# Graph layer: edge MLP, mean by destination, node MLP, layer norm

A Trainium2 kernel in Tile, and a series of changes to it. Each change is traced through the code, then its result is given.

The kernel builds two node tables from x, one for sources (`atab`) and one for destinations (`btab`, three bf16 terms, most of it made during the main loop), and finds for each tile of 128 edges the window of destinations that it covers. The main loop then takes groups of 512 edges: GpSimd gathers source rows, PE adds the destination rows through one-hot matmuls into a PSUM tile `ph`, ScalarE applies the ReLU into `h1`, and PE and DVE form the second layer in `h2s`. Later steps sum `h2s` by destination on PE, copy and turn the sums, and add them to windows of `acc`, after which `node_stage` runs the node MLP and the layer norm in pieces. PE, ScalarE and DVE follow the order of the code under `manual_schedule`, while Tile sets the waits between engines and hands out slots, with `ph` in pool p1 and all other PSUM tiles of the loop from `bank()` in p2. A conditional block at the end repeats groups whose windows were too narrow.

## The inputs

The reference program's inputs, by name, type and shape:

~~~text
x: float32 [6250, 128]
src: int32 [100000]
dst: int32 [100000]
L0_gnn_Wm1: float32 [256, 256]
L0_gnn_bm1: float32 [256]
L0_gnn_Wm2: float32 [256, 256]
L0_gnn_bm2: float32 [256]
L0_gnn_Wm3: float32 [256, 128]
L0_gnn_bm3: float32 [128]
L0_gnn_Wn1: float32 [256, 256]
L0_gnn_bn1: float32 [256]
L0_gnn_Wn2: float32 [256, 128]
L0_gnn_bn2: float32 [128]
~~~

## The kernel

This version passes the check below.

~~~python
import math
from contextlib import ExitStack
import concourse.bass as bass
import concourse.tile as tile
from concourse import mybir
from concourse.bass import ds
from concourse.masks import make_identity
from concourse._compat import with_exitstack
F32 = mybir.dt.float32
BF16 = mybir.dt.bfloat16
I32 = mybir.dt.int32
AF = mybir.ActivationFunctionType
ALU = mybir.AluOpType
AX = mybir.AxisListType
ENG = mybir.EngineType
PSUM = bass.MemoryType.PSUM
DRAM = bass.MemoryType.DRAM
P = 128
EPS = 1e-5
NONE = 16384
WN = 32
WB = 21
LATE = 6
HALVES = 54 - LATE
PAIRS = 80 - LATE
XS = 1
B_FIRST = 4
B_EARLY = 8
B_FROM = 10
@with_exitstack
def kernel_body(
    ctx: ExitStack,
    tc: tile.TileContext,
    x: bass.AP,
    src: bass.AP,
    dst: bass.AP,
    wm1: bass.AP,
    bm1: bass.AP,
    wm2: bass.AP,
    bm2: bass.AP,
    wm3: bass.AP,
    bm3: bass.AP,
    wn1: bass.AP,
    bn1: bass.AP,
    wn2: bass.AP,
    bn2: bass.AP,
    out: bass.AP,
):
    nc = tc.nc
    N, D = x.shape
    E = src.shape[0]
    H = wm1.shape[1]
    HC = H // P
    GT = 4
    GE = GT * P
    HE = 2 * P
    NG = -(-E // GE)
    NGF = E // GE
    LAST = E - NGF * GE
    LT = -(-LAST // P)
    NT = -(-N // P)
    NTF = N // P
    NPAD = NT * P
    NQ = 2 * WN
    R = NG // 2
    assert D == P and HC == 2 and NG == NGF + 1 and NG == 2 * R and R <= P and NG % 4 == 0
    assert E % 16 == 0 and (N - 1) + N // 16 * WB + WB < NONE
    assert LT == 2 and N < NONE and GT * WN == P and NTF % 4 == 0 and NT == NTF + 1 and B_EARLY % 4 == 0
    assert N - 1 + WB + 1 <= NPAD and 3 * WB + 1 == NQ
    assert LATE % 2 == 0 and HALVES < PAIRS < R - LATE
    NACC = N + WN
    LE = LATE * 2 * GE
    GL = NG - 2 * LATE
    assert (E - LE) % 16 == 0 and GL % 4 == 0
    REGIONS = ((0, PAIRS, 2), (PAIRS, R - LATE, 1), (R - LATE, R, 2))
    wide_of = [n for r0, r1, n in REGIONS for _ in range(2 * (r1 - r0))]
    unit_at, units = [], 0
    for g in range(NG):
        unit_at.append(units)
        units += GT // wide_of[g]
    const = ctx.enter_context(tc.tile_pool(name="const", bufs=1))
    dram = ctx.enter_context(tc.tile_pool(name="dram", bufs=1, space=DRAM))
    srcT = const.tile([P, NG, GT], I32, name="srcT")
    srcX = const.tile([P, 2 * XS, GT], I32, name="srcX")
    srcP = const.tile([P, 4, GT], I32, name="srcP")
    dloc = const.tile([P, NG, GT], F32, name="dloc")
    starts_i = const.tile([WN + 1, NG * GT], I32, name="starts_i")
    tilei, uniti = starts_i[0:1], starts_i[WN:WN + 1]
    morei = const.tile([1, NG], I32, name="morei")
    again_i = const.tile([1, 1], I32, name="again_i")
    RT = 2 * GT
    least = const.tile([R, RT], F32, name="least")
    ints = const.tile([R, RT + 2], I32, name="ints")
    x_sb = const.tile([P, NT, D], F32, name="x_sb")
    xT = const.tile([P, NT * P], F32, name="xT")
    acc = const.tile([P, HC + 1, NACC], F32, name="acc")
    atab = dram.tile([NT * P, H], F32, name="atab")
    btab = dram.tile([NPAD, 3, H], BF16, name="btab")
    reltab = dram.tile([2, NG, HE], BF16, name="reltab")
    dpad = dram.tile([NG * GE], I32, name="dpad")
    basetab = dram.tile([NG * GT], F32, name="basetab")
    idle = const.tile([P, HE], BF16, name="idle")
    nc.vector.memset(idle, 0.0)
    ident = const.tile([P, P], F32, name="ident")
    make_identity(nc, ident)
    iota_n = const.tile([P, 1, WN], F32, name="iota_n")
    nc.gpsimd.iota(iota_n, pattern=[[0, 1], [1, WN]], base=0, channel_multiplier=0,
                   allow_small_or_imprecise_dtypes=True)
    iota_b = const.tile([P, 1, WN], F32, name="iota_b")
    nc.vector.tensor_copy(iota_b, iota_n)
    nc.vector.memset(iota_b[:, :, WB:], 4.0 * NONE)
    row_i = const.tile([P, 1], I32, name="row_i")
    nc.gpsimd.iota(row_i, pattern=[[0, 1]], base=0, channel_multiplier=1)
    in_pairs = const.tile([R, 1], F32, name="in_pairs")
    in_halves = const.tile([R, 1], F32, name="in_halves")
    late = const.tile([R, 1], F32, name="late")
    nc.vector.tensor_scalar(late, row_i[:R], float(R - LATE), None, op0=ALU.is_ge)
    for t, n in ((in_pairs, PAIRS), (in_halves, HALVES)):
        nc.vector.tensor_scalar(t, row_i[:R], float(n), None, op0=ALU.is_lt)
        nc.vector.tensor_add(t, t, late)
    NB = 2 * P
    pieces = [(max(n0, WN), min(n0 + NB, N)) for n0 in range(0, N, NB)] + [(0, WN)]
    def due_row(n1):
        u = math.sqrt(n1 / N)
        return math.ceil((u + 5.5 * math.sqrt(u * (1 - u) / E)) * E / (2 * GE))
    assert due_row(WN) > LATE
    due = [min(due_row(n1), R) - LATE for _, n1 in pieces[:-1]] + [R]
    ended = const.tile([R, 1], F32, name="ended")
    nc.vector.memset(ended, 0.0)
    made = const.tile([R, 1], F32, name="made")
    nc.vector.tensor_scalar(made, row_i[:R], float(P), float(-P - WB - 1), op0=ALU.mult, op1=ALU.add)
    nc.vector.tensor_scalar(made, made, float(B_FIRST * P - WB - 1), float(N - 1), op0=ALU.max, op1=ALU.min)
    p_i = const.tile([P, 1], I32, name="p_i")
    for h in range(2):
        nc.gpsimd.iota(p_i[h * NQ:(h + 1) * NQ, :], pattern=[[0, 1]], base=0, channel_multiplier=1)
    nc.vector.tensor_scalar(p_i, p_i, 43.0, None, op0=ALU.mult)
    nc.vector.tensor_scalar(p_i, p_i, 7, None, op0=ALU.logical_shift_right)
    iota_p = const.tile([P, 1], F32, name="iota_p")
    past = const.tile([P, 1], F32, name="past")
    nc.vector.tensor_copy(iota_p, p_i)
    nc.vector.tensor_scalar(past, iota_p, float(WB), 4.0 * NONE, op0=ALU.is_ge, op1=ALU.mult)
    nc.vector.tensor_add(iota_p, iota_p, past)
    row_of = const.tile([P, 1], F32, name="row_of")
    nc.vector.tensor_copy(row_of, row_i)
    for r in due:
        if r < R - LATE:
            nc.vector.scalar_tensor_tensor(ended, row_of[:R], float(r), ended, op0=ALU.is_ge, op1=ALU.add)
    nc.vector.tensor_scalar(ended, ended, float(NB), None, op0=ALU.mult)
    nc.vector.scalar_tensor_tensor(ended, late, 0.0, ended, op0=ALU.is_equal, op1=ALU.mult)
    eps = const.tile([P, 1], F32, name="eps")
    nc.vector.memset(eps, EPS)
    zero = const.tile([P, 1], F32, name="zero")
    nc.vector.memset(zero, 0.0)
    def load_rows(eng, t, edges):
        row = 2 * GE
        last = (E - LE) // row
        for r0, r1, e in ((0, last // 16 * 16, LE), (last // 16 * 16, last, LE + last // 16 * 16 * row), (R - LATE, R, 0)):
            eng.dma_start(t[r0:r1, :], edges[e:e + (r1 - r0) * row].rearrange("(r e) -> r e", e=row))
        eng.dma_start(t[last:last + 1, :E - LE - last * row], edges[LE + last * row:].rearrange("(r e) -> r e", r=1))
        assert last + 1 == R - LATE and 64 <= last
    w1 = const.tile([P, 2, H], F32, name="w1")
    w2 = const.tile([P, HC, H], F32, name="w2")
    w3 = const.tile([P, HC, D], F32, name="w3")
    b1 = const.tile([P, HC], F32, name="b1")
    b2 = const.tile([P, HC], F32, name="b2")
    nb2 = const.tile([P, 1, H], F32, name="nb2")
    b3 = const.tile([P, 1], F32, name="b3")
    b23 = const.tile([P, 1], F32, name="b23")
    bu1 = const.tile([P, HC], F32, name="bu1")
    wu1 = const.tile([P, 2, H], F32, name="wu1")
    wu2 = const.tile([P, HC, D], F32, name="wu2")
    bu2 = const.tile([P, 1, D], F32, name="bu2")
    x_flat = x_sb.rearrange("p t d -> p (t d)")
    NH = GT * (H + 1)
    h2s = [x_flat[:, k * NH:(k + 1) * NH].rearrange("p (j h) -> p j h", j=GT) for k in range(4)]
    SPARE = 4 * NH
    assert SPARE + 2 * 3 * H + 2 * H <= NT * P
    b_rows = x_flat[:, SPARE:SPARE + 2 * 3 * H].bitcast(BF16).rearrange("p (t c h) -> p t c h", t=4, c=3)
    b_rest = x_flat[:, SPARE + 2 * 3 * H:SPARE + 2 * 3 * H + 2 * H].rearrange("p (t h) -> p t h", t=2)
    assert 2 * 4 * NB <= NT * P - SPARE
    def node_part(k, at, n):
        at = SPARE + k % 2 * 4 * NB + at * NB
        return x_flat[:, at:at + n * NB]
    acc_flat = acc.rearrange("p c n -> p (c n)")
    def scratch(at, n, p=P):
        return acc_flat[:p, at:at + n]
    x_rows = [scratch(g * GE, GE).rearrange("p (j d) -> p j d", j=GT) for g in range(2 * XS)]
    x_turned = [scratch((2 * XS + k) * GE, GE) for k in range(2)]
    assert (XS + 1) * 2 * GE <= NACC
    AT = 2 * NACC
    dst_f = scratch(AT + 5 * 2 * GE, 2 * GE, R).rearrange("r (s e) -> r s e", s=2)
    BT = 2 * GE * (XS + 1)
    b_more, b_last = (scratch(BT + k * 2 * H, 2 * H).rearrange("p (t h) -> p t h", t=2) for k in range(2))
    b_next = scratch(BT + 4 * H, 2 * 3 * H).bitcast(BF16).rearrange("p (t c h) -> p t c h", t=4, c=3)
    assert BT + 10 * H <= NACC
    def b_term(t0, pbt, bt, rest, last):
        m = min(2, NT - t0)
        i = t0 % 4
        terms = bt[:, i:i + m]
        if not last:
            nc.scalar.copy(terms[:, :, 0], pbt[:, :m])
            nc.vector.tensor_sub(rest[:, :m], pbt[:, :m], terms[:, :, 0])
            return
        nc.scalar.copy(terms[:, :, 1], rest[:, :m])
        nc.vector.tensor_sub(terms[:, :, 2], rest[:, :m], terms[:, :, 1])
        if i + m == 4 or t0 + m == NT:
            n0 = (t0 - i) * P
            nc.sync.dma_start(btab[n0:n0 + (i + m) * P].rearrange("(p i) c h -> p i c h", p=P), bt[:, :i + m])
    def b_terms(t0, pbt, bt, rest):
        for last in (False, True):
            b_term(t0, pbt, bt, rest, last)
    def row_of_table(ap, n, k):
        return ap[:, :n * k].rearrange("o (r k) -> o r k", k=k)
    def first_rows():
        with nc.allow_non_contiguous_dma(reason="a few numbers a row"):
            nc.sync.dma_start(row_of_table(tilei, R, RT), ints[:, :RT])
    def more_rows():
        with nc.allow_non_contiguous_dma(reason="a few numbers a row"):
            u = 0
            for r0, r1, n in REGIONS:
                k = RT // n
                nc.sync.dma_start(row_of_table(uniti[:, u:], r1 - r0, k), ints[r0:r1, 0:RT:n])
                u += (r1 - r0) * k
            assert u == units
            nc.sync.dma_start(row_of_table(morei, R, 2), ints[:, RT:])
            nc.sync.dma_start(basetab.rearrange("(r k) -> r k", k=RT), least)
    edge = ExitStack()
    ld = edge.enter_context(tc.tile_pool(name="ld", bufs=4, side="right"))
    halves = [slice(h * NQ, (h + 1) * NQ) for h in range(2)]
    def places(q):
        rb = ld.tile([P, 4, HE], BF16, name="places", bufs=2)
        for h, half in enumerate(halves):
            rows = reltab[h, 4 * q:4 * q + 4].rearrange("(o g) e -> o g e", o=1)
            nc.sync.dma_start(rb[half], rows.to_broadcast([NQ, 4, HE]))
        return rb
    with tc.tile_pool(name="prep", bufs=1) as prep, tc.tile_pool(name="pp", bufs=3, space=PSUM) as pp, tc.tile_pool(
        name="pb", bufs=5, space=PSUM
    ) as pb:
        src_i, dst_i = (scratch(AT + k * 2 * GE, 2 * GE, R).bitcast(I32) for k in range(2))
        real, src_f, rel = (scratch(AT + k * 2 * GE, 2 * GE, R) for k in (2, 3, 4))
        assert AT + 6 * 2 * GE <= 3 * NACC
        tail = (E - LE) % (2 * GE)
        HEAD = 2 * XS * GT
        src_h = prep.tile([HEAD, P], I32, name="src_h")
        src_hf = prep.tile([HEAD, P], F32, name="src_hf")
        nc.vector.memset(src_i[64:, tail:], 0)
        nc.vector.memset(dst_i[64:, tail:], NONE)
        with tc.high_priority():
            nc.scalar.dma_start(w1, wm1.rearrange("(k p) h -> p k h", p=P))
            xb = x[:NTF * P, :].rearrange("(b p i) d -> p b i d", p=P, i=4)
            for i0 in (0, 2):
                nc.sync.dma_start(x_sb[:, i0:i0 + 2, :], xb[:, 0, i0:i0 + 2])
            nc.sync.dma_start(src_h, src[LE:LE + HEAD * P].rearrange("(c p) -> c p", p=P))
            nc.vector.tensor_copy(src_hf, src_h)
            t = 4
            for n in (4, 8, 8, 8, 8, 8):
                n = min(n, NTF - t)
                nc.sync.dma_start(x_sb[:, t:t + n, :].rearrange("p (b i) d -> p b i d", i=4),
                                  xb[:, t // 4:(t + n) // 4])
                t += n
                if t == 16:
                    load_rows(nc.sync, dst_i, dst)
                elif t == 32:
                    load_rows(nc.sync, src_i, src)
            assert t == NTF
            nc.sync.dma_start(x_sb[:N - NTF * P, NTF, :], x[NTF * P:, :])
        with nc.allow_non_contiguous_dma(reason="a bias, one value a partition"):
            nc.scalar.dma_start(b1, bm1.rearrange("(c p) -> p c", p=P))
        nc.sync.dma_start(nb2[:, 0, :], bm2.rearrange("(o h) -> o h", o=1).to_broadcast([P, H]))
        nc.sync.dma_start(w2, wm2.rearrange("(k p) h -> p k h", p=P))
        nc.vector.memset(xT[:, N:], 0.0)
        most = prep.tile([R, RT], F32, name="most")
        span_i = prep.tile([R, RT], I32, name="span_i")
        more = prep.tile([R, 2, RT], F32, name="more")
        offs = prep.tile([R, 2, RT], F32, name="offs")
        first_of = prep.tile([R, RT], F32, name="first_of")
        worst = prep.tile([R, 2, 2], F32, name="worst")
        def by_tile(ap):
            return ap.rearrange("r (k e) -> r k e", e=P)
        def index_work():
            nc.vector.tensor_reduce(least, by_tile(dst_i), AX.X, ALU.min)
            nc.vector.tensor_scalar(least, least, made, None, op0=ALU.min)
            yield
            nc.vector.scalar_tensor_tensor(real, dst_i, float(N), dst_i, op0=ALU.is_lt, op1=ALU.mult)
            yield
            nc.vector.tensor_reduce(most, by_tile(real), AX.X, ALU.max)
            yield
            nc.vector.tensor_tensor(most, most, least, op=ALU.max)
            nc.vector.tensor_sub(most, most, least)
            nc.vector.tensor_scalar(span_i, most, 5.0, 0.0, op0=ALU.subtract, op1=ALU.max)
            nc.vector.tensor_scalar(span_i, span_i, 4, None, op0=ALU.logical_shift_right)
            nc.vector.tensor_copy(more[:, 0], span_i)
            pair, unit = offs[:, 0], offs[:, 1]
            even = least.rearrange("r (k o) -> r k o", o=2)
            nc.vector.tensor_tensor(pair.rearrange("r (k o) -> r k o", o=2), even,
                                    even[:, :, :1].to_broadcast([R, GT, 2]), op=ALU.subtract)
            nc.vector.tensor_scalar(unit, pair, in_pairs, None, op0=ALU.mult)
            nc.vector.tensor_scalar(pair, pair, in_halves, None, op0=ALU.mult)
            nc.vector.tensor_sub(first_of, least, pair)
            yield
            nc.vector.tensor_tensor(by_tile(rel.bitcast(BF16)[:, :2 * GE]), by_tile(dst_i),
                                    first_of.rearrange("r (k o) -> r k o", o=1).to_broadcast([R, RT, P]),
                                    op=ALU.subtract)
            nc.sync.dma_start(reltab.rearrange("h (r s) e -> r s h e", s=2),
                              rel.bitcast(BF16)[:, :2 * GE].rearrange("r (s h e) -> r s h e", s=2, h=2))
            yield
            for s in range(2):
                nc.vector.tensor_copy(src_f[:, s * GE:(s + 1) * GE].rearrange("r (u h e) -> r u h e", u=GT, h=2),
                                      src_i[:, s * GE:(s + 1) * GE].rearrange("r (h u e) -> r u h e", h=2, u=GT))
            yield
            over = more[:, 1]
            nc.vector.tensor_add(over, most, unit)
            nc.vector.tensor_add(first_of, most, pair)
            nc.vector.scalar_tensor_tensor(over, over, float(WB - WN), first_of, op0=ALU.add, op1=ALU.max)
            nc.vector.tensor_scalar(over, over, float(WB - 1), None, op0=ALU.subtract)
            nc.vector.scalar_tensor_tensor(over, unit, -1.0, over, op0=ALU.mult, op1=ALU.max)
            nc.vector.scalar_tensor_tensor(over, pair, -1.0, over, op0=ALU.mult, op1=ALU.max)
            nc.vector.tensor_scalar(first_of, least, ended, -1.0, op0=ALU.subtract, op1=ALU.mult)
            nc.vector.tensor_tensor(over, over, first_of, op=ALU.max)
            nc.vector.scalar_tensor_tensor(first_of, most, 1.0 - WN, least, op0=ALU.add, op1=ALU.add)
            nc.vector.scalar_tensor_tensor(over, first_of, late, over, op0=ALU.mult, op1=ALU.max)
            nc.vector.tensor_reduce(worst, more.rearrange("r t (s j) -> r t s j", s=2), AX.X, ALU.max)
            nc.vector.tensor_scalar(worst[:, 1], worst[:, 1], 0.0, 1.0, op0=ALU.max, op1=ALU.min)
            nc.vector.tensor_copy(ints[:, :RT], least)
            nc.vector.scalar_tensor_tensor(ints[:, RT:], worst[:, 0], 1.0, worst[:, 1], op0=ALU.add, op1=ALU.mult)
            nc.vector.tensor_sub(unit, least, unit)
            nc.vector.scalar_tensor_tensor(unit.rearrange("r (s j) -> r s j", s=2),
                                           worst[:, 1].rearrange("r (s o) -> r s o", o=1).to_broadcast([R, 2, GT]),
                                           4.0 * NONE, unit.rearrange("r (s j) -> r s j", s=2),
                                           op0=ALU.mult, op1=ALU.add)
            yield
            nc.vector.tensor_tensor(by_tile(dst_f.rearrange("r s e -> r (s e)")), by_tile(dst_i),
                                    unit.rearrange("r (k o) -> r k o", o=1).to_broadcast([R, RT, P]),
                                    op=ALU.subtract)
        order = ExitStack()
        order.enter_context(tc.manual_schedule(engines={ENG.PE}))
        turns = ExitStack()
        turns.enter_context(tc.manual_schedule(engines={ENG.Activation, ENG.DVE}))
        BLOCKS = -(-NT // 4)
        a_rows = [scratch(NACC + k * GT * H, GT * H).rearrange("p (i h) -> p i h", i=GT) for k in range(NACC // (GT * H))]
        def heads():
            ph = pp.tile([P, HEAD], F32, name="ph", tag="pp")
            nc.tensor.transpose(ph, src_hf, ident[:HEAD, :HEAD])
            nc.vector.tensor_copy(srcX.rearrange("p g j -> p (g j)"), ph)
            for g in range(2 * XS):
                for j in range(GT):
                    nc.gpsimd.indirect_dma_start(
                        out=x_rows[g][:, j, :], out_offset=None, in_=x[:, :],
                        in_offset=bass.IndirectOffsetOnAxis(ap=srcX[:, g, j:j + 1], axis=0))
        def products(t0, m, k):
            pbt = pb.tile([P, 2, H], F32, name="pbt")
            for a in range(m):
                nc.tensor.matmul(pbt[:, a, :], xT[:, (t0 + a) * P:(t0 + a + 1) * P], w1[:, k, :],
                                 start=True, stop=True)
            return pbt
        def a_table(t0, copy, rows):
            m = min(2, NT - t0)
            copy(rows[:, t0 % 4:t0 % 4 + m], products(t0, m, 0)[:, :m])
        def a_store(t0, rows):
            m = min(4, NT - t0)
            nc.sync.dma_start(atab[t0 * P:(t0 + m) * P, :].rearrange("(p i) h -> p i h", p=P), rows[:, :m])
        def turn(t0):
            m = min(4, NT - t0)
            pt = pp.tile([P, 4, P], F32, name="pt", tag="pp")
            for i in range(m):
                n = min(P, N - (t0 + i) * P)
                nc.tensor.transpose(pt[:, i, :n], x_sb[:n, t0 + i, :], ident[:n, :n])
            w = min(m * P, N - t0 * P)
            cut = 2 * P if t0 == 0 else w
            for copy, a, b in ((nc.scalar.copy, 0, cut), (nc.vector.tensor_copy, cut, w)):
                if a < b:
                    copy(xT[:, t0 * P + a:t0 * P + b], pt.rearrange("p i n -> p (i n)")[:, a:b])
        def source_columns(s):
            ps = pp.tile([P, GT, R], F32, name="ps", tag="pp")
            for j in range(GT):
                nc.tensor.transpose(ps[:, j, :], src_f[:, s * GE + j * P:s * GE + (j + 1) * P], ident[:R, :R])
            nc.vector.tensor_copy(srcT.rearrange("p (r s) j -> p s j r", s=2)[:, s], ps)
        def x_turn(g):
            px, xt = pp.tile([P, GT * P], F32, name="px", tag="pp"), x_turned[g % 2]
            for j in range(GT):
                nc.tensor.transpose(px[:, j * P:(j + 1) * P], x_rows[g][:, j, :], ident)
            (nc.vector.tensor_copy if g % 2 else nc.scalar.copy)(xt, px)
            return xt
        busy = pp.tile([P, 2, HE], F32, name="busy", tag="pp")
        for k in range(14):
            nc.tensor.matmul(busy[:, k % 2], idle[:, :P], idle, start=True, stop=True)
        turn(0)
        heads()
        for k in range(4):
            nc.tensor.matmul(busy[:, k % 2], idle[:, :P], idle, start=True, stop=True)
        work = index_work()
        for i in range(BLOCKS):
            tiles = range(4 * i, min(4 * i + 4, NT), 2)
            rows = a_rows[i % len(a_rows)]
            for n, t0 in enumerate(tiles):
                if n == (i == 0) and i + 1 < BLOCKS:
                    turn(4 * i + 4)
                a_table(t0, nc.vector.tensor_copy if n else nc.scalar.copy, rows)
            for _ in range(0 if i < 1 else 1):
                next(work, None)
            a_store(4 * i, rows)
            if i == BLOCKS - 5:
                first_rows()
            if BLOCKS - 4 <= i < BLOCKS - 2:
                source_columns(i - BLOCKS + 4)
        for _ in work:
            pass
        assert XS == 1 and B_FIRST == 4 and B_EARLY == 8
        xts = {g: x_turn(g) for g in range(2 * XS)}
        nc.vector.tensor_scalar(nb2, nb2, -1.0, None, op0=ALU.mult)
        first_places = places(0)
        early = [(t0, products(t0, 2, 1), b_rows, rest) for t0, rest in zip(range(0, B_FIRST, 2), (b_rest, b_more))]
        for last in (False, True):
            for parts in early:
                b_term(*parts, last)
    def late_loads():
        nc.sync.dma_start(w3, wm3.rearrange("(k p) h -> p k h", p=P))
        nc.sync.dma_start(wu1, wn1.rearrange("(k p) h -> p k h", p=P))
        with nc.allow_non_contiguous_dma(reason="a bias, one value a partition"):
            nc.sync.dma_start(b2, bm2.rearrange("(c p) -> p c", p=P))
            nc.sync.dma_start(b3, bm3.rearrange("(c p) -> p c", p=P))
            nc.sync.dma_start(bu1, bn1.rearrange("(c p) -> p c", p=P))
        nc.sync.dma_start(wu2, wn2.rearrange("(k p) h -> p k h", p=P))
    with edge, tc.tile_pool(name="wk", bufs=2) as wk, tc.tile_pool(
        name="p1", bufs=2, space=PSUM
    ) as p1, tc.tile_pool(name="p2", bufs=4, space=PSUM) as p2:
        h2s.append(wk.tile([P, GT, H + 1], F32, name="h2_more", bufs=1))
        for t in h2s:
            nc.vector.memset(t[:, :, H:], 1.0)
        def bank():
            return p2.tile([P, 2, H], F32, name="bank")
        def flat_bank():
            return bank().rearrange("p t h -> p (t h)")
        def gather(idx):
            ag = ld.tile([P, GT, H], F32, name="rows")
            for j in range(GT):
                nc.gpsimd.indirect_dma_start(
                    out=ag[:, j, :], out_offset=None, in_=atab[:, :],
                    in_offset=bass.IndirectOffsetOnAxis(ap=idx[:, j:j + 1], axis=0))
            return ag
        def fetch(firsts, nk):
            bw = ld.tile([P, 2, H], BF16, name="terms", bufs=6)
            for j in range(0, len(firsts), 2 // nk):
                terms = btab[ds(firsts[j], WB + 1)].rearrange("n c h -> (n c) h")
                nc.sync.dma_start(bw[halves[j // 2], j % 2, :], terms[:NQ])
            return bw
        def hot_rows(rb):
            oht = wk.tile([P, 2, HE], BF16, name="oht")
            nc.vector.tensor_scalar(oht, rb, iota_p, None, op0=ALU.is_equal)
            return oht
        def hot_nodes(dl, ng, iota):
            oh = wk.tile([P, 2, GT, WN], F32, name="oh", bufs=6)
            nc.vector.tensor_tensor(oh[:, :ng].rearrange("p g j n -> p (g j) n"),
                                    iota.to_broadcast([P, ng * GT, WN]),
                                    dl.rearrange("p (j o) -> p j o", o=1).to_broadcast([P, ng * GT, WN]),
                                    op=ALU.is_equal)
            return oh
        def open_layer(ag, nt, xt=None):
            nh = nt // 2
            ph = p1.tile([P, 2, HC, HE], F32, name="ph")
            for c in range(HC):
                if xt is not None:
                    for h in range(nh):
                        nc.tensor.matmul(ph[:, h, c, :], w1[:, 0, c * P:(c + 1) * P], xt[:, h * HE:(h + 1) * HE],
                                         start=(c == 0), stop=False, skip_group_check=True)
                    continue
                for u in range(GT):
                    for h in range(nh):
                        nc.tensor.matmul(ph[:, h, c, u * NQ:(u + 1) * NQ], ag[halves[h], u, c * P:(c + 1) * P],
                                         ident[halves[h], halves[h]], is_transpose=True,
                                         start=(c == 0 and u == 0), stop=False, skip_group_check=True)
            return ph
        def first_layer(ag, bw, oht, nt, nk, ph=None):
            nh = nt // 2
            if ph is None:
                ph = open_layer(ag, nt)
            n = HE // nk
            for c in range(HC):
                for k in range(nk):
                    for h in range(nh):
                        nc.tensor.matmul(ph[:, h, c, k * n:(k + 1) * n], bw[halves[h], k, c * P:(c + 1) * P],
                                         oht[halves[h], k * n:(k + 1) * n], start=False, stop=True,
                                         skip_group_check=True)
            h1 = wk.tile([P, HC, GE], F32, name="h1", bufs=3)
            for c in range(HC):
                nc.scalar.activation(h1[:, c, :nh * HE].rearrange("p (h e) -> p h e", h=nh), ph[:, :nh, c, :],
                                     AF.Relu, bias=b1[:, c:c + 1])
            return h1
        def second_layer(h1, h2, nt):
            for j0 in range(0, nt, 2):
                ph2 = bank()
                for j in range(j0, j0 + 2):
                    for c in range(HC):
                        nc.tensor.matmul(ph2[:, j - j0, :], h1[:, c, j * P:(j + 1) * P],
                                         w2[:, c, :], start=(c == 0), stop=(c == HC - 1))
                nc.vector.tensor_tensor(h2[:, j0:j0 + 2, :H], ph2, nb2.to_broadcast([P, 2, H]), op=ALU.max)
        def sums(banks):
            pgs = []
            for windows in banks:
                pg = flat_bank()
                for t in range(max(map(len, windows))):
                    for w, tiles in enumerate(windows):
                        oh, h2 = tiles[t]
                        nc.tensor.matmul(pg[w * WN:(w + 1) * WN, :H + 1], oh, h2, start=(t == 0),
                                         stop=(t == len(tiles) - 1), skip_group_check=True)
                pgs.append(pg)
            return pgs
        def part_of(pgs, nts):
            part = wk.tile([P, 2, H + 1], F32, name="part", bufs=1)
            for i, (pg, nt) in enumerate(zip(pgs, nts)):
                nc.scalar.copy(part[:nt * WN, i], pg[:nt * WN, :H + 1])
            return part
        def turned(part, nts):
            pts = [flat_bank()[:, :2 * (HC + 1) * NQ].rearrange("p (g c q) -> p g c q", g=2, q=NQ) for _ in range(2)]
            for i, nt in enumerate(nts):
                for c in range(HC + 1):
                    for h in range(nt // 2):
                        rows = (part[halves[h], i, c * P:(c + 1) * P] if c < HC
                                else part[halves[h], i, H:].to_broadcast([NQ, P]))
                        nc.tensor.matmul(pts[h][:, i, c, :], rows, ident[halves[h], halves[h]], is_transpose=True,
                                         start=True, stop=True, skip_group_check=True)
            return pts
        def add_up(pts, firsts, nts):
            for h in range(2):
                for i in range(len(nts)):
                    for j in range(2 * h, min(2 * h + 2, nts[i])):
                        window = acc[:, :, ds(firsts[i][j], WN)]
                        k = j % 2 * WN
                        nc.vector.tensor_add(window, window, pts[h][:, i, :, k:k + WN])
        def load_bases(ap, n, engine):
            _, firsts = nc.values_load_multi_w_load_instructions(
                ap[:, :n], engines=(engine,), min_val=0, max_val=N - 1,
                skip_runtime_bounds_check_because="the least of a window's destinations, or that "
                "and further windows, held to the nodes")
            return list(firsts)
        NP = NG // 2
        NTS = [LT if g == GL - 1 else GT for g in range(NG)]
        st = {}
        def nk_of(g):
            return 1 if g < 2 * HALVES or g >= GL else 2
        def make_hot(p):
            ohts[p] = hot_rows(rels[p // 2][:, 2 * (p % 2):2 * (p % 2) + 2])
            make_nodes(p)
        def make_nodes(p):
            ohs[p] = hot_nodes(dloc[:, 2 * p:2 * p + 2, :].rearrange("p g j -> p (g j)"), 2, iota_n)
        def units_of(g):
            q, n = g // 2, wide_of[g]
            tiles = [(ohs[q][:, g % 2, j, :], h2s[g % len(h2s)][:, j, :]) for j in range(NTS[g])]
            return [tiles[j:j + n] for j in range(0, NTS[g], n)]
        PIECE = -(-NACC // 8)
        clears = [acc[:, c, k * PIECE:min((k + 1) * PIECE, NACC)] for c in reversed(range(HC + 1)) for k in range(8)]
        def clear(n):
            for k in range(n):
                if k % 2:
                    nc.scalar.copy(clears[0], zero.to_broadcast(list(clears[0].shape)))
                else:
                    nc.vector.memset(clears[0], 0.0)
                clears.pop(0)
        def shape_of(k):
            n0, n1 = pieces[k]
            n = 1 if n1 == N or n1 - n0 == WN else 2
            return n1 - n0, n, (n1 - n0) // n
        def strided(ap, k):
            w, n, r = shape_of(k)
            return ap.rearrange("p (n i) -> p i n", i=n)
        def x_of(k):
            n0, n1 = pieces[k]
            if n1 == N:
                return xT[:, n0:n1]
            at = n0 // (2 * NB) * 2 * NB
            part = slice((n0 - at) // 4, (n1 - at) // 4)
            if n1 - n0 == WN:
                return xT[:, at:at + 2 * NB].rearrange("p (q n) -> p q n", q=4)[:, :, part]
            return xT[:, at:at + 2 * NB].rearrange("p (j i n) -> p i j n", j=2, i=2)[:, :, :, part]
        def rows_of(tab, k):
            n0, n1 = pieces[k]
            return tab[n0:n1, :].rearrange("(p i) d -> p i d", i=shape_of(k)[1])
        def node_stage(k, apart):
            n0, n1 = pieces[k]
            w, n, r = shape_of(k)
            xr = wk.tile([P, 2, D], F32, name="xr")
            nc.sync.dma_start(xr[:r, :n], rows_of(x, k))
            agg, rc = node_part(k, 0, 1)[:, :w], node_part(k, 1, 1)[:, :w]
            nc.vector.tensor_scalar_max(rc, acc[:, HC, n0:n1], 1.0)
            nc.vector.reciprocal(rc, rc)
            if apart:
                yield
            pmt = flat_bank()
            for c in range(HC):
                nc.tensor.matmul(pmt[:, :w], w3[:, c, :], acc[:, c, n0:n1], start=(c == 0), stop=(c == HC - 1))
            by_i = agg.rearrange("p (i n) -> p i n", i=n)
            nc.vector.scalar_tensor_tensor(by_i, strided(acc[:, HC, n0:n1], k), b23, strided(pmt[:, :w], k),
                                           op0=ALU.mult, op1=ALU.add)
            nc.vector.tensor_mul(by_i, by_i, strided(rc, k))
            yield
            nc.vector.scalar_tensor_tensor(xr[:r, :n], xr[:r, :n], 2.0, bu2[:r].to_broadcast([r, n, D]),
                                           op0=ALU.mult, op1=ALU.add)
            put = bank()
            for c in range(HC):
                here = put[:, c, :w]
                if n == 2:
                    here = here.rearrange("p (i n j) -> p i j n", i=2, j=2)
                elif n1 != N:
                    here = here.rearrange("p (n q) -> p q n", q=4)
                nc.tensor.matmul(here, wu1[:, 0, c * P:(c + 1) * P], x_of(k), start=(c == 0), stop=False,
                                 skip_group_check=True)
            u = node_part(k, 2, 2).rearrange("p (c n) -> p c n", c=HC)
            for c in range(HC):
                nc.tensor.matmul(put[:, c, :w], wu1[:, 1, c * P:(c + 1) * P], agg, start=False, stop=True,
                                 skip_group_check=True)
            for c in range(HC):
                nc.scalar.activation(u[:, c, :w], put[:, c, :w], AF.Relu, bias=bu1[:, c:c + 1])
            yield
            pot = flat_bank().rearrange("p (i d) -> p i d", d=D)
            for i in range(n):
                for c in range(HC):
                    nc.tensor.matmul(pot[:r, i, :], u[:, c, i * r:(i + 1) * r], wu2[:, c, :],
                                     start=(i == 0 and c == 0), stop=(c == HC - 1), skip_group_check=True)
            y = wk.tile([P, 2, D], F32, name="y")
            nc.vector.tensor_add(y[:r, :n], xr[:r, :n], pot[:r, :n])
            stats = wk.tile([P, 2, 6], F32, name="stats")
            mv = wk.tile([P, 2, 2], F32, name="mv")
            for i in range(n):
                nc.vector.bn_stats(stats[:r, i, :], y[:r, i, :])
                nc.vector.bn_aggr(mv[:r, i, :], stats[:r, i, :])
            sd = wk.tile([P, 2], F32, name="sd")
            nc.scalar.activation(sd[:r, :n], mv[:r, :n, 1], AF.Sqrt, bias=eps[:r])
            if apart:
                yield
            rs = wk.tile([P, 2], F32, name="rs")
            nc.vector.reciprocal(rs[:r, :n], sd[:r, :n])
            sh = wk.tile([P, 2], F32, name="sh")
            nc.vector.scalar_tensor_tensor(sh[:r, :n], mv[:r, :n, 0], -1.0, rs[:r, :n], op0=ALU.mult, op1=ALU.mult)
            for i in range(n):
                nc.scalar.activation(y[:r, i, :], y[:r, i, :], AF.Identity, bias=sh[:r, i:i + 1], scale=rs[:r, i:i + 1])
            yield
            nc.sync.dma_start(rows_of(out, k), y[:r, :n, :])
        def sources(g):
            return srcP[:, g % 4, :] if g == 4 or (g > 4 and g % 2) else srcT[:, g, :]
        def pace(g):
            return srcP[:, g % 4, :], srcT[:, g, :]
        ohs, ohts, rels, jobs = {}, {}, {}, {}
        for r0, r1, n in REGIONS:
            for g in range(2 * r0, 2 * r1, 2):
                jobs[g + 4] = [[g], [g + 1]] if n == 1 else [range(g, g + 2)]
        del jobs[NG + 2]
        jobs[NG] += [[NG - 2]]
        jobs[NG + 1] = [[NG - 1]]
        B_STEPS = B_FROM + 2 * (NT - B_EARLY) + 2
        added = {g: at + (2 if at < NG else 1) for at, gs in jobs.items() for k in gs for g in k}
        begins, step = {}, B_STEPS
        for k, r in enumerate(due):
            step = max(step, max(added[g] for g in range(min(2 * r, NG))))
            begins[step] = k
            step += 2
        assert max(begins) < NG + 7
        nodes, terms, rows = [], {}, {}
        def turn_sums(turning):
            if turning:
                part, gs, nws = turning
                firsts = [load_bases(uniti[0:1, unit_at[k]:unit_at[k] + n], n, ENG.DVE) for k, n in zip(gs, nws)]
                add_up(turned(part, nws), firsts, nws)
        def late_weights():
            late_loads()
            none = wk.tile([16, (NG * GE - E) // 16], I32, name="none", bufs=1)
            nc.vector.memset(none, NONE)
            for to, rows in ((dpad[E - LE:GL * GE], none), (dpad[:E - LE], dst[LE:]), (dpad[GL * GE:], dst[:LE])):
                nc.sync.dma_start(to.rearrange("(p e) -> p e", p=16),
                                  rows if rows is none else rows.rearrange("(p e) -> p e", p=16))
            nc.sync.dma_start(bu2[:, 0, :], bn2.rearrange("(o h) -> o h", o=1).to_broadcast([P, D]))
        def made_weights():
            most_more = wk.tile([1, 1], F32, name="most_more", bufs=1)
            nc.vector.tensor_reduce(most_more, morei, AX.X, ALU.max)
            nc.vector.tensor_scalar(again_i, most_more, 1.0, None, op0=ALU.min)
            pb3 = bank().rearrange("p t h -> p (t h)")[:, :1]
            for c in range(HC):
                nc.tensor.matmul(pb3, w3[:, c, :], b2[:, c:c + 1], start=(c == 0), stop=(c == HC - 1))
            nc.vector.tensor_add(b23, b3, pb3)
        turning = None
        rels[0] = first_places
        def first_step():
            for k in xts:
                xts[k] = open_layer(None, NTS[k], xts[k])
            ohts[0] = hot_rows(rels[0][:, :2])
            for h in range(2):
                pd = flat_bank()[:, :GT * R].rearrange("p (j r) -> p j r", j=GT)
                for j in range(GT):
                    nc.tensor.transpose(pd[:, j, :], dst_f[:, h, j * P:(j + 1) * P], ident[:R, :R])
                nc.scalar.copy(dloc.rearrange("p (r s) j -> p s j r", s=2)[:, h], pd)
            early = []
            for t0, rest in zip(range(B_FIRST, B_EARLY, 2), (b_more, b_last)):
                pbt = bank()
                for a in range(2):
                    nc.tensor.matmul(pbt[:, a, :], xT[:, (t0 + a) * P:(t0 + a + 1) * P], w1[:, 1, :],
                                     start=True, stop=True)
                early.append((t0, pbt, b_next, rest))
            for last in (False, True):
                for parts in early:
                    b_term(*parts, last)
            busy = bank()
            for k in range(24):
                nc.tensor.matmul(busy[:, k % 2], idle[:, :P], idle, start=True, stop=True)
            make_nodes(0)
        for g in range(-4, NG + 14, 2):
            for i in range(g + 4, min(g + 6, NG)):
                terms[i] = fetch(load_bases(tilei[0:1, i * GT:(i + 1) * GT], NTS[i], ENG.SP), nk_of(i))
            if g < -2:
                continue
            if (g + 2) % 4 == 0 and g + 6 < NG:
                rels[(g + 6) // 4] = places((g + 6) // 4)
            if g < 0:
                continue
            turning = turn_sums(turning)
            if g == 0:
                first_step()
            for k in (g, g + 1):
                if k < NG:
                    s = st[k] = {}
                    s["h1"] = first_layer(rows.pop(k, None), terms.pop(k), ohts[k // 2][:, k % 2], NTS[k], nk_of(k),
                                          xts.pop(k, None))
                    if k == 2:
                        nc.scalar.copy(*pace(5))
                if 2 * XS <= k + 2 < NG:
                    rows[k + 2] = gather(sources(k + 2))
                if k % 2 == 0 and k + 2 < NG:
                    make_hot(k // 2 + 1)
                if k > NG:
                    turning = turn_sums(turning)
                if k < NG and 0 <= k - 1 < NG:
                    second_layer(st.pop(k - 1)["h1"], h2s[(k - 1) % len(h2s)], NTS[k - 1])
                if k in jobs:
                    gs = jobs.pop(k)
                    units_now = [[w for i in ks for w in units_of(i)] for ks in gs]
                    nws = [len(u) for u in units_now]
                    turning = part_of(sums(units_now), nws), [ks[0] for ks in gs], nws
                if k >= NG and 0 <= k - 1 < NG:
                    second_layer(st.pop(k - 1)["h1"], h2s[(k - 1) % len(h2s)], NTS[k - 1])
                if k % 2 == 0 and 2 <= k and k + 5 < NG:
                    nc.vector.tensor_copy(*pace(k + 5))
                if k == 1:
                    nc.vector.tensor_copy(*pace(4))
                if k in begins:
                    nodes.append(node_stage(begins[k], begins[k] + 2 < len(pieces)))
                nodes = [stage for stage in nodes if next(stage, nodes) is not nodes]
            if g < 6:
                clear(8)
            if g == 0:
                more_rows()
            t0 = B_EARLY + (g - B_FROM) // 2
            if g >= B_FROM and (g - B_FROM) % 4 == 0 and t0 < NT:
                pbt = bank()
                for a in range(min(2, NT - t0)):
                    nc.tensor.matmul(pbt[:, a, :], xT[:, (t0 + a) * P:(t0 + a + 1) * P], w1[:, 1, :],
                                     start=True, stop=True)
                b_terms(t0, pbt, b_rows, b_rest)
            if g == 18:
                late_weights()
            if g == 60:
                made_weights()
            if g == NG + 2:
                with tc.high_priority():
                    again = nc.values_load(
                        again_i[0:1, 0:1], min_val=0, max_val=1,
                        skip_runtime_bounds_check_because="0 or 1, by its computation")
        assert not st and not jobs and not turning and not clears and not xts and not terms and not rows
        assert not nodes
        turns.close()
        order.close()
        dpad_row = dpad.rearrange("(o e) -> o e", o=1)
        with tc.If(again > 0, preferred_fallthrough_block=True, label="again"):
            with tc.For_i(0, NG, 1) as g:
                more = nc.values_load(
                    morei[0:1, ds(g, 1)], min_val=0, max_val=N // 16,
                    skip_runtime_bounds_check_because="the difference of two nodes over 16")
                dcol = wk.tile([P, GT], I32, name="dcol", bufs=1)
                bcol = wk.tile([P, GT], F32, name="bcol", bufs=1)
                dl = wk.tile([P, GT], F32, name="dl", bufs=1)
                db = wk.tile([P, HE], I32, name="db", bufs=1)
                with nc.allow_non_contiguous_dma(reason="a destination a partition"):
                    nc.sync.dma_start(dcol, dpad[ds(g * GE, GE)].rearrange("(j p) -> p j", p=P))
                for h, half in enumerate(halves):
                    nc.sync.dma_start(db[half], dpad_row[:, ds(g * GE + h * HE, HE)].to_broadcast([NQ, HE]))
                nc.sync.dma_start(bcol, basetab.rearrange("(o t) -> o t", o=1)[:, ds(g * GT, GT)].to_broadcast([P, GT]))
                nc.vector.tensor_sub(dl, dcol, bcol)
                with tc.For_i(0, more, 1):
                    idx = wk.tile([P, GT], I32, name="idx")
                    nc.vector.tensor_copy(idx, srcT[:, ds(g, 1), :].rearrange("p o j -> p (o j)"))
                    pbc = wk.tile([P, 2], F32, name="pbc")
                    for h, half in enumerate(halves):
                        nc.vector.tensor_scalar(pbc[half], bcol[half, 2 * h:2 * h + 2], iota_p[half], None, op0=ALU.add)
                    ti = wk.tile([1, GT], I32, name="ti")
                    nc.vector.tensor_scalar_min(ti, tilei[0:1, ds(g * GT, GT)], float(N - 1))
                    ag, bw = gather(idx), fetch(load_bases(ti, GT, ENG.SP), 2)
                    oht = wk.tile([P, 2, HE], BF16, name="oht")
                    for k in range(2):
                        nc.vector.tensor_scalar(oht[:, 0, k * P:(k + 1) * P], db[:, k * P:(k + 1) * P], pbc[:, k:k + 1],
                                                None, op0=ALU.is_equal)
                    oh = hot_nodes(dl, 1, iota_b)
                    h1 = first_layer(ag, bw, oht[:, 0], GT, 2)
                    second_layer(h1, h2s[0], GT)
                    part = part_of(sums([[[(oh[:, 0, j, :], h2s[0][:, j, :])] for j in range(GT)]]), [GT])
                    add_up(turned(part, [GT]), [load_bases(ti, GT, ENG.DVE)], [GT])
                    for t, by in ((tilei[0:1, ds(g * GT, GT)], float(WB)), (bcol, float(WB)), (dl, -float(WB))):
                        nc.vector.tensor_scalar(t, t, by, None, op0=ALU.add)
            for k in range(len(pieces)):
                for _ in node_stage(k, False):
                    pass
_INS = ['x', 'src', 'dst', 'L0_gnn_Wm1', 'L0_gnn_bm1', 'L0_gnn_Wm2', 'L0_gnn_bm2', 'L0_gnn_Wm3',
        'L0_gnn_bm3', 'L0_gnn_Wn1', 'L0_gnn_bn1', 'L0_gnn_Wn2', 'L0_gnn_bn2']
_OUTS = [((6250, 128), 'float32')]
def kernel(**inputs):
    import numpy as _np
    import concourse.bacc as _bacc
    import concourse.tile as _tile
    from concourse import mybir as _mybir
    from concourse.bass_utils import run_bass_kernel_spmd as _run
    nc = _bacc.Bacc("TRN2", target_bir_lowering=False, num_devices=1)
    arrays, args = {}, []
    for name in _INS:
        a = _np.ascontiguousarray(inputs[name])
        arrays[f"in_{name}_dram"] = a
        args.append(nc.dram_tensor(f"in_{name}_dram", a.shape, _mybir.dt.from_np(a.dtype), kind="ExternalInput").ap())
    for i, (shape, dtype) in enumerate(_OUTS):
        dt = _mybir.dt.from_np(_np.dtype(dtype))
        args.append(nc.dram_tensor(f"out_{i}_dram", shape, dt, kind="ExternalOutput").ap())
    with _tile.TileContext(nc) as tc:
        kernel_body(tc, *args)
    r = _run(nc, [arrays], core_ids=[0])
    got = tuple(r.results[0][f"out_{i}_dram"] for i in range(len(_OUTS)))
    return got[0]
~~~

## The check

Each version is built for the chip and then run in the instruction-level simulator with its race detector on. The run must end, and the outputs must be finite and agree with the reference within bounds. A version can fail by a data race (a PSUM bank conflict among them), a semaphore race, a deadlock, NaN or inf, wrong values, a read of memory that it has not written, or a refusal by the build. The simulator fills memory that was never written with NaN and refuses most reads of bytes that still belong to an earlier tile. Tile gives a tile its slot at its first write; tiles of one tag take their slots in the order in which the code first writes them, while other ready work may be reordered; a deadlock over slots is found when the kernel is built.

## Change 1, to the kernel above

~~~diff
--- before.py
+++ after.py
@@ -422,8 +422,8 @@
             nc.sync.dma_start(bu1, bn1.rearrange("(c p) -> p c", p=P))
         nc.sync.dma_start(wu2, wn2.rearrange("(k p) h -> p k h", p=P))
     with edge, tc.tile_pool(name="wk", bufs=2) as wk, tc.tile_pool(
-        name="p1", bufs=2, space=PSUM
-    ) as p1, tc.tile_pool(name="p2", bufs=4, space=PSUM) as p2:
+        name="p1", bufs=1, space=PSUM
+    ) as p1, tc.tile_pool(name="p2", bufs=6, space=PSUM) as p2:
         h2s.append(wk.tile([P, GT, H + 1], F32, name="h2_more", bufs=1))
         for t in h2s:
             nc.vector.memset(t[:, :, H:], 1.0)
@@ -486,14 +486,30 @@
                 nc.scalar.activation(h1[:, c, :nh * HE].rearrange("p (h e) -> p h e", h=nh), ph[:, :nh, c, :],
                                      AF.Relu, bias=b1[:, c:c + 1])
             return h1
+        def row_halves(outs, h1, n, swap):
+            for a in range(n):
+                for c in range(HC):
+                    for h, half in enumerate(halves):
+                        i = h ^ swap
+                        j = i * n + a
+                        yield nc.tensor.matmul(outs[i][:, a, :], h1[half, c, j * P:(j + 1) * P], w2[half, c, :],
+                                               start=(not swap and a == 0 and c == 0),
+                                               stop=(swap == 1 and c == HC - 1), skip_group_check=True)
+        def second_begun(h1, nt):
+            outs = [bank() for _ in halves]
+            return h1, outs, list(row_halves(outs, h1, nt // 2, 0))[-1]
+        def second_ended(begun, h2, nt):
+            h1, outs, last = begun
+            n = nt // 2
+            for k, ins in enumerate(row_halves(outs, h1, n, 1)):
+                if k == 0:
+                    tc.add_manual_dep(ins.ins, last.ins.name, mybir.DependencyInfo(
+                        mybir.DependencyClass.Sync, mybir.DependencyReason.DATA), reason="one bank, two row halves")
+            for i, ph2 in enumerate(outs):
+                nc.vector.tensor_tensor(h2[:, i * n:(i + 1) * n, :H], ph2[:, :n], nb2.to_broadcast([P, n, H]),
+                                        op=ALU.max)
         def second_layer(h1, h2, nt):
-            for j0 in range(0, nt, 2):
-                ph2 = bank()
-                for j in range(j0, j0 + 2):
-                    for c in range(HC):
-                        nc.tensor.matmul(ph2[:, j - j0, :], h1[:, c, j * P:(j + 1) * P],
-                                         w2[:, c, :], start=(c == 0), stop=(c == HC - 1))
-                nc.vector.tensor_tensor(h2[:, j0:j0 + 2, :H], ph2, nb2.to_broadcast([P, 2, H]), op=ALU.max)
+            second_ended(second_begun(h1, nt), h2, nt)
         def sums(banks):
             pgs = []
             for windows in banks:
@@ -679,8 +695,7 @@
         turning = None
         rels[0] = first_places
         def first_step():
-            for k in xts:
-                xts[k] = open_layer(None, NTS[k], xts[k])
+            xts[0] = open_layer(None, NTS[0], xts[0])
             ohts[0] = hot_rows(rels[0][:, :2])
             for h in range(2):
                 pd = flat_bank()[:, :GT * R].rearrange("p (j r) -> p j r", j=GT)
@@ -716,6 +731,8 @@
             for k in (g, g + 1):
                 if k < NG:
                     s = st[k] = {}
+                    if k == 1:
+                        xts[1] = open_layer(None, NTS[1], xts[1])
                     s["h1"] = first_layer(rows.pop(k, None), terms.pop(k), ohts[k // 2][:, k % 2], NTS[k], nk_of(k),
                                           xts.pop(k, None))
                     if k == 2:
@@ -726,8 +743,13 @@
                     make_hot(k // 2 + 1)
                 if k > NG:
                     turning = turn_sums(turning)
-                if k < NG and 0 <= k - 1 < NG:
-                    second_layer(st.pop(k - 1)["h1"], h2s[(k - 1) % len(h2s)], NTS[k - 1])
+                if k < NG:
+                    for i in (k - 2, k - 1):
+                        s = st.get(i, {})
+                        if "begun" not in s and i == k - 1 >= 0:
+                            s["begun"] = second_begun(s["h1"], NTS[i])
+                        if "begun" in s and (i == k - 2 or k == NG - 1):
+                            second_ended(st.pop(i)["begun"], h2s[i % len(h2s)], NTS[i])
                 if k in jobs:
                     gs = jobs.pop(k)
                     units_now = [[w for i in ks for w in units_of(i)] for ks in gs]
~~~

The change gives p1 one buffer and p2 six, opens group 1's ph at k == 1, and splits second_layer into 64-row halves begun and ended a step apart, with one manual dependency. Two things are to be checked: whether that dependency keeps opposite row halves from writing one outs bank at once, and whether the banks held between steps leave bank() enough slots.

In `row_halves` the bank is `i = h ^ swap`: with swap 0, rows 64-127 write `outs[1]`; with swap 1, rows 0-63 do. Group 0's last begun matmul (a = 1, c = 1) writes `outs[1]` at k = 1, and its first ended one writes the same bank at k = 2. The manual dependency joins these two, both on PE, in the order that PE's fixed schedule already issues them; no other engine's wait enters. The `ph` slot that PE awaits for group 2 is freed by group 1's ReLU, whose matmuls stand ahead of `second_begun`, and the readers of `outs` come after `second_ended`'s matmuls.

So no wait covers the last begun write. The Trainium skill, "PSUM — Partial Sum Buffer", says that different row tiles cannot access one bank at the same time and that software must order them. At `k == NG - 1` the two calls even stand back to back on PE.

A begun pair holds two of six slots; `sums` asks for at most two and `turned` for two, so slots suffice. The first unordered pair is the one on group 0's `outs[1]`.

Verdict: it fails with a data race.

Result: the version failed with a data race.

~~~text
PsumBankConflict: PSUM bank conflict (core 0): PE WRITE(bank_724) and the earlier PE WRITE(bank_724) both use PSUM bank 2, partitions 0-31, and nothing orders them: the earlier instruction is PE instruction #247 and engine PE is only synchronized with PE instructions through #239. PSUM collision: two Tensor Engine matmuls from different row tiles (stationary operands at SBUF partitions 64 and 0, tiling mode 64x128) write the same PSUM bank quadrant (partitions 0-127 and 0-127) without ordering. The PE array runs different row tiles of one tiling mode concurrently; on trn2 this is NRT error 1004 (PSUM_COLLISION) at 4 or more fp32 columns per matmul and silently wrong sums at 1-2 columns. Order the two with a semaphore wait, or put them on different banks. (neuron-cc's scheduler fences such pairs, in a pass concourse does not run; Tile serializes the accesses to each PSUM bank.)
[cut]
~~~

## Change 2, to the kernel above

~~~diff
--- before.py
+++ after.py
@@ -422,8 +422,8 @@
             nc.sync.dma_start(bu1, bn1.rearrange("(c p) -> p c", p=P))
         nc.sync.dma_start(wu2, wn2.rearrange("(k p) h -> p k h", p=P))
     with edge, tc.tile_pool(name="wk", bufs=2) as wk, tc.tile_pool(
-        name="p1", bufs=2, space=PSUM
-    ) as p1, tc.tile_pool(name="p2", bufs=4, space=PSUM) as p2:
+        name="p1", bufs=1, space=PSUM
+    ) as p1, tc.tile_pool(name="p2", bufs=6, space=PSUM) as p2:
         h2s.append(wk.tile([P, GT, H + 1], F32, name="h2_more", bufs=1))
         for t in h2s:
             nc.vector.memset(t[:, :, H:], 1.0)
@@ -679,8 +679,7 @@
         turning = None
         rels[0] = first_places
         def first_step():
-            for k in xts:
-                xts[k] = open_layer(None, NTS[k], xts[k])
+            xts[0] = open_layer(None, NTS[0], xts[0])
             ohts[0] = hot_rows(rels[0][:, :2])
             for h in range(2):
                 pd = flat_bank()[:, :GT * R].rearrange("p (j r) -> p j r", j=GT)
@@ -716,6 +715,8 @@
             for k in (g, g + 1):
                 if k < NG:
                     s = st[k] = {}
+                    if k == 1:
+                        xts[1] = open_layer(None, NTS[1], xts[1])
                     s["h1"] = first_layer(rows.pop(k, None), terms.pop(k), ohts[k // 2][:, k % 2], NTS[k], nk_of(k),
                                           xts.pop(k, None))
                     if k == 2:
~~~

The change gives p1 one buffer and p2 six, and moves group 1's open_layer call from first_step to just before its first_layer at k == 1. Two things are to be checked: whether group 0's ph is fully read by instructions ordered ahead of group 1's first write, and whether x_turned[1] stays intact inside acc until the later open_layer reads it.

At g = 0 `first_step` opens only `xts[0]`, in p1's single slot. `first_layer` for k = 0 then adds four matmuls on PE, and two `AF.Relu` activations copy that `ph` into `h1`. Both calls precede `xts[1] = open_layer(None, NTS[1], xts[1])` in the code, which is PE's fixed order. Group 1's first write waits for those two ScalarE reads, and these need only matmuls that stand ahead of it on PE. From k = 2 on, `first_layer` opens its own `ph` after group k - 1's activations, so one slot serves one live tile.

`x_turned[1]` is `scratch(3 * GE, GE)`, columns 1536 to 2047 of `acc_flat`, inside channel 0 of 6282 columns. `b_more`, which `first_step` writes through `b_term`, starts at `BT` = 2048, just past it, and `b_last` and `b_next` lie higher. `clear(8)` runs after both k of g = 0, 2 and 4 and takes channel 2, then 1, then 0, so channel 0 is zeroed at g = 4. The first `add_up` follows at g = 6, after `jobs[4]`. The read at k = 1 therefore finds its columns intact.

Verdict: it passes the check.

Result: the version passed the check.

## Change 3, on top of change 2

~~~diff
--- before.py
+++ after.py
@@ -424,6 +424,7 @@
     with edge, tc.tile_pool(name="wk", bufs=2) as wk, tc.tile_pool(
         name="p1", bufs=1, space=PSUM
     ) as p1, tc.tile_pool(name="p2", bufs=6, space=PSUM) as p2:
+        seen = wk.tile([1, 1], F32, name="seen", bufs=1)
         h2s.append(wk.tile([P, GT, H + 1], F32, name="h2_more", bufs=1))
         for t in h2s:
             nc.vector.memset(t[:, :, H:], 1.0)
@@ -486,14 +487,29 @@
                 nc.scalar.activation(h1[:, c, :nh * HE].rearrange("p (h e) -> p h e", h=nh), ph[:, :nh, c, :],
                                      AF.Relu, bias=b1[:, c:c + 1])
             return h1
+        def row_halves(outs, h1, n, swap):
+            for a in range(n):
+                for c in range(HC):
+                    for h, half in enumerate(halves):
+                        i = h ^ swap
+                        j = i * n + a
+                        yield nc.tensor.matmul(outs[i][:, a, :], h1[half, c, j * P:(j + 1) * P], w2[half, c, :],
+                                               start=(not swap and a == 0 and c == 0),
+                                               stop=(swap == 1 and c == HC - 1), skip_group_check=True)
+        def second_begun(h1, nt):
+            outs = [bank() for _ in halves]
+            list(row_halves(outs, h1, nt // 2, 0))
+            nc.scalar.copy(seen, outs[1][:1, 0, :1])
+            return h1, outs
+        def second_ended(begun, h2, nt):
+            h1, outs = begun
+            n = nt // 2
+            list(row_halves(outs, h1, n, 1))
+            for i, ph2 in enumerate(outs):
+                nc.vector.tensor_tensor(h2[:, i * n:(i + 1) * n, :H], ph2[:, :n], nb2.to_broadcast([P, n, H]),
+                                        op=ALU.max)
         def second_layer(h1, h2, nt):
-            for j0 in range(0, nt, 2):
-                ph2 = bank()
-                for j in range(j0, j0 + 2):
-                    for c in range(HC):
-                        nc.tensor.matmul(ph2[:, j - j0, :], h1[:, c, j * P:(j + 1) * P],
-                                         w2[:, c, :], start=(c == 0), stop=(c == HC - 1))
-                nc.vector.tensor_tensor(h2[:, j0:j0 + 2, :H], ph2, nb2.to_broadcast([P, 2, H]), op=ALU.max)
+            second_ended(second_begun(h1, nt), h2, nt)
         def sums(banks):
             pgs = []
             for windows in banks:
@@ -727,8 +743,13 @@
                     make_hot(k // 2 + 1)
                 if k > NG:
                     turning = turn_sums(turning)
-                if k < NG and 0 <= k - 1 < NG:
-                    second_layer(st.pop(k - 1)["h1"], h2s[(k - 1) % len(h2s)], NTS[k - 1])
+                if k < NG:
+                    for i in (k - 2, k - 1):
+                        s = st.get(i, {})
+                        if "begun" not in s and i == k - 1 >= 0:
+                            s["begun"] = second_begun(s["h1"], NTS[i])
+                        if "begun" in s and (i == k - 2 or k == NG - 1):
+                            second_ended(st.pop(i)["begun"], h2s[i % len(h2s)], NTS[i])
                 if k in jobs:
                     gs = jobs.pop(k)
                     units_now = [[w for i in ks for w in units_of(i)] for ks in gs]
~~~

The change splits second_layer into 64-row halves, begun in one step and ended in the next, with a ScalarE copy of one element of outs[1] into seen between them. Two things are to be checked: whether that copy makes second_ended's matmuls wait for all of second_begun's on both banks, and whether the banks held between steps leave bank() slots for sums and turned.

For four tiles `second_begun` issues eight matmuls, four to each bank, and the eighth writes `outs[1][:, 1]`. `nc.scalar.copy(seen, outs[1][:1, 0, :1])` reads that bank, and Tile tracks PSUM by bank, so the copy waits for the eighth matmul although it reads one element. The Trainium skill, "TensorE: Matmul & The Clock Gate", states that matmuls end in program order, so `outs[0]`'s four are done as well. `second_ended`'s first matmul has i = 0 ^ 1 = 1: it writes `outs[1]`, must follow the copy's read, and makes PE wait on ScalarE. The other seven stand behind it. After that, `outs[1]` takes only rows 0-63 and `outs[0]` only rows 64-127.

At step k, `second_ended` for k - 2 comes before `second_begun` for k - 1, so one pair is held across steps: two of six slots. The other four serve `turned`, two banks read by `add_up`, and `sums`, at most two read by `part_of`. Those readers precede later requests in the code, so every awaited slot is freed by work already ahead. `h1` needs groups k - 2, k - 1 and k, its three slots.

Verdict: it passes the check.

Result: the version passed the check.

## Change 4, on top of change 3

~~~diff
--- before.py
+++ after.py
@@ -743,13 +743,8 @@
                     make_hot(k // 2 + 1)
                 if k > NG:
                     turning = turn_sums(turning)
-                if k < NG:
-                    for i in (k - 2, k - 1):
-                        s = st.get(i, {})
-                        if "begun" not in s and i == k - 1 >= 0:
-                            s["begun"] = second_begun(s["h1"], NTS[i])
-                        if "begun" in s and (i == k - 2 or k == NG - 1):
-                            second_ended(st.pop(i)["begun"], h2s[i % len(h2s)], NTS[i])
+                if k < NG and 0 <= k - 1 < NG:
+                    second_layer(st.pop(k - 1)["h1"], h2s[(k - 1) % len(h2s)], NTS[k - 1])
                 if k in jobs:
                     gs = jobs.pop(k)
                     units_now = [[w for i in ks for w in units_of(i)] for ks in gs]
~~~

The change runs second_begun and second_ended back to back within one step, through second_layer, instead of ending each group one step later. Two things are to be checked: whether the copy into seen still separates opposite row halves on each outs bank when nothing else lies between them, and whether every st entry is popped once, with its h2s tile filled before units_of uses it.

`second_layer` is `second_ended(second_begun(h1, nt), h2, nt)`. For nt = 4 the eighth begun matmul writes `outs[1]` from rows 64-127, and the next PE instruction writes `outs[1]` from rows 0-63. Between them ScalarE's copy reads `outs[1]`: by bank it follows the eighth matmul, and the ninth must follow the copy. PE therefore stops there until the begun matmuls have ended, `outs[0]`'s included, as they stand earlier in a queue that completes in order. ScalarE reaches the copy, since the two ReLUs of `first_layer` ahead of it need matmuls that PE issued before `second_begun`.

Each k below NG sets `st[k]`. The line `if k < NG and 0 <= k - 1 < NG:` pops k - 1 for k = 1 to NG - 1, and `if k >= NG and 0 <= k - 1 < NG:` pops NG - 1 at k = NG, once each. Group i is thus filled at step i + 1. `jobs[g + 4]` reads g and g + 1, filled at g + 1 and g + 2; `jobs[NG]` adds NG - 2, filled at NG - 1; `jobs[NG + 1]` reads NG - 1, filled at NG. With five `h2s` tiles the next tenant, i + 5, is written at i + 6, after those reads.

Verdict: it passes the check.

Result: the version passed the check.

## Change 5, to the kernel above

~~~diff
--- before.py
+++ after.py
@@ -422,8 +422,8 @@
             nc.sync.dma_start(bu1, bn1.rearrange("(c p) -> p c", p=P))
         nc.sync.dma_start(wu2, wn2.rearrange("(k p) h -> p k h", p=P))
     with edge, tc.tile_pool(name="wk", bufs=2) as wk, tc.tile_pool(
-        name="p1", bufs=2, space=PSUM
-    ) as p1, tc.tile_pool(name="p2", bufs=4, space=PSUM) as p2:
+        name="p1", bufs=1, space=PSUM
+    ) as p1, tc.tile_pool(name="p2", bufs=6, space=PSUM) as p2:
         h2s.append(wk.tile([P, GT, H + 1], F32, name="h2_more", bufs=1))
         for t in h2s:
             nc.vector.memset(t[:, :, H:], 1.0)
~~~

The change cuts pool p1 from two buffers to one and raises pool p2 from four to six, leaving all the code that uses them as it was. Two things are to be checked: whether p1 and p2 together still fit PSUM's eight banks, and whether both ph tiles that first_step opens can get a slot before first_layer reads the first of them.

A `ph` tile is `[P, 2, HC, HE]` in fp32: 2 * 2 * 256 * 4 = 4096 bytes a partition, two banks of 2 KiB. A `bank` tile is `[P, 2, H]`, 2048 bytes, one bank. One slot in p1 and six in p2 make 2 + 6 = 8 banks, so PSUM holds both pools.

`first_step` loops `for k in xts:` over keys 0 and 1, and each `open_layer` call makes a new `ph` and writes it with four matmuls. `first_layer` for k = 0 is called after `first_step` returns. It adds four more matmuls to group 0's `ph`, and its two `nc.scalar.activation` calls are the last reads of that tile.

PE runs in code order, since `tc.manual_schedule(engines={ENG.PE})` is open until `order.close()`. Its fifth matmul on `ph` tiles opens group 1 and needs a slot, while the single slot belongs to group 0. That slot is freed by ScalarE's two activations, these wait for group 0's `first_layer` matmuls, and those stand on PE behind the matmul that waits. The circle closes with one slot for two tiles, and no order of the other engines opens it.

Verdict: it deadlocks.

Result: the version deadlocked.

~~~text
DeadlockException: Deadlock detected!
Tile ph_618 (needed by I-619, InstMatmult from kernel.py::464) is waiting for a slot of tag 'ph' (without tag= or offset=, a tile's tag is its name) of pool 'p1' (bufs=1); all of that tag's slots are held by ph_613.
Tile places_773 (needed by I-774, InstDMACopy from kernel.py::234) is waiting for a slot of tag 'places' (without tag= or offset=, a tile's tag is its name) of pool 'ld' (bufs=2); all of that tag's slots are held by places_502, places_586.
Tile xr_8789 (needed by I-8790, InstDMACopy from kernel.py::582) is waiting for a slot of tag 'xr' (without tag= or offset=, a tile's tag is its name) of pool 'wk' (bufs=2); all of that tag's slots are held by xr_8393, xr_8577.
If the tiles on a line above must be live at the same time, raise bufs= for their tag or give some of them another tag.
[cut]
~~~

## Change 6, to the kernel above

~~~diff
--- before.py
+++ after.py
@@ -726,14 +726,12 @@
                     make_hot(k // 2 + 1)
                 if k > NG:
                     turning = turn_sums(turning)
-                if k < NG and 0 <= k - 1 < NG:
-                    second_layer(st.pop(k - 1)["h1"], h2s[(k - 1) % len(h2s)], NTS[k - 1])
                 if k in jobs:
                     gs = jobs.pop(k)
                     units_now = [[w for i in ks for w in units_of(i)] for ks in gs]
                     nws = [len(u) for u in units_now]
                     turning = part_of(sums(units_now), nws), [ks[0] for ks in gs], nws
-                if k >= NG and 0 <= k - 1 < NG:
+                if 0 <= k - 1 < NG:
                     second_layer(st.pop(k - 1)["h1"], h2s[(k - 1) % len(h2s)], NTS[k - 1])
                 if k % 2 == 0 and 2 <= k and k + 5 < NG:
                     nc.vector.tensor_copy(*pace(k + 5))
~~~

The change moves the main loop's second_layer call for group k - 1 behind the jobs block, so that sums and part_of of a step come first at every k. Two things are to be checked: whether every h2s tile that units_of names was filled in an earlier step and not yet overwritten, and whether bank()'s four slots are released in the new order.

Group i is filled by `second_layer` at step i + 1, now after that step's jobs block. `jobs[g + 4]` reads groups g and g + 1, filled at g + 1 and g + 2. `jobs[NG]` also reads NG - 2, filled at NG - 1, and `jobs[NG + 1]` reads NG - 1, filled at NG. Each fill is in an earlier step. `h2s` has five tiles, so group g's tile is next written for group g + 5 at step g + 6, and group g + 1's at g + 7, both after the sums of step g + 4. At that step `second_layer` writes group g + 3, a different tile.

The jobs block runs on PE and ScalarE, and `second_layer` on PE and DVE, so the order of ScalarE and of DVE stays and only PE's changes. `sums` takes at most two banks, which `part_of` copies out before the next call of `bank()`. `second_layer` takes a bank at a time, each read by its `op=ALU.max`; `turned` takes two, read by `add_up`. Each reader comes in code order before a later request, and it needs only matmuls already ahead on PE, so four slots keep turning.

Verdict: it passes the check.

Result: the version passed the check.

## Change 7, on top of change 2

~~~diff
--- before.py
+++ after.py
@@ -487,13 +487,20 @@
                                      AF.Relu, bias=b1[:, c:c + 1])
             return h1
         def second_layer(h1, h2, nt):
-            for j0 in range(0, nt, 2):
-                ph2 = bank()
-                for j in range(j0, j0 + 2):
+            n = nt // 2
+            outs = [bank() for _ in halves]
+            for a in range(n):
+                for s in range(2):
                     for c in range(HC):
-                        nc.tensor.matmul(ph2[:, j - j0, :], h1[:, c, j * P:(j + 1) * P],
-                                         w2[:, c, :], start=(c == 0), stop=(c == HC - 1))
-                nc.vector.tensor_tensor(h2[:, j0:j0 + 2, :H], ph2, nb2.to_broadcast([P, 2, H]), op=ALU.max)
+                        for h, half in enumerate(halves):
+                            i = h ^ s
+                            j = i * n + a
+                            nc.tensor.matmul(outs[i][:, a, :], h1[half, c, j * P:(j + 1) * P], w2[half, c, :],
+                                             start=(a == 0 and s == 0 and c == 0), stop=(s == 1 and c == HC - 1),
+                                             skip_group_check=True)
+            for i, ph2 in enumerate(outs):
+                nc.vector.tensor_tensor(h2[:, i * n:(i + 1) * n, :H], ph2[:, :n], nb2.to_broadcast([P, n, H]),
+                                        op=ALU.max)
         def sums(banks):
             pgs = []
             for windows in banks:
~~~

The change rewrites second_layer to split each contraction into two 64-row halves, alternating between two outs banks and swapping halves within each tile a. Two things are to be checked: whether matmuls of different row halves are kept from writing the same outs bank at the same time, and whether each start flag clears its bank only before any partial sum there is needed.

For group 0, nt = 4 and n = 2, and the loops run a, s, c, h with `i = h ^ s`. At a = 0, s = 0 the order on PE is `outs[0]` from rows 0-63, `outs[1]` from rows 64-127, then the same two for c = 1. The fifth matmul has s = 1, c = 0, h = 0: rows 0-63 into `outs[1][:, 0]`. The fourth wrote the same 256 columns of that bank from rows 64-127. They are neighbours on one queue, and both readers, the `op=ALU.max` instructions, come after all sixteen matmuls, so no other engine's wait falls between.

Issue order does not keep them apart, since matmuls of different row tiles run at once in the array. The Trainium skill, "PSUM — Partial Sum Buffer", gives two such writes to one bank and quadrant as a collision, an error at four or more fp32 columns.

`start` is set at a = 0, s = 0, c = 0, once in each bank and first there. The later a = 1 columns find clear bits and overwrite, so the flags lose nothing. The unordered pair on `outs[1]` is what breaks.

Verdict: it fails with a data race.

Result: the version failed with a data race.

~~~text
PsumBankConflict: PSUM bank conflict (core 0): PE WRITE(bank_724) and the earlier PE WRITE(bank_724) both use PSUM bank 2, partitions 0-31, and nothing orders them: the earlier instruction is PE instruction #243 and engine PE is only synchronized with PE instructions through #227. PSUM collision: two Tensor Engine matmuls from different row tiles (stationary operands at SBUF partitions 64 and 0, tiling mode 64x128) write the same PSUM bank quadrant (partitions 0-127 and 0-127) without ordering. The PE array runs different row tiles of one tiling mode concurrently; on trn2 this is NRT error 1004 (PSUM_COLLISION) at 4 or more fp32 columns per matmul and silently wrong sums at 1-2 columns. Order the two with a semaphore wait, or put them on different banks. (neuron-cc's scheduler fences such pairs, in a pass concourse does not run; Tile serializes the accesses to each PSUM bank.)
[cut]
~~~
